# A change to a kernel

A Trainium2 kernel in Tile for eight cores. Each change is traced through the code before it is run; then its result is given, and at the end why.

## The inputs

From the reference program:

~~~python
kernel_name = 'mk_adaln_ffn_d2_seqx_r4_14c0d7'
~~~

The reference program's inputs, by name, type and shape, before any split over the cores:

~~~text
x: bfloat16 [8, 256, 256]
cond_8: bfloat16 [8, 8]
L0_cond_W_base: bfloat16 [256, 256]
L0_cond_b_base: bfloat16 [256]
L0_cond_As: bfloat16 [8, 16, 256]
L0_cond_Bs: bfloat16 [8, 256, 16]
L0_ffn_ln_g: bfloat16 [256]
L0_ffn_ln_b: bfloat16 [256]
L0_ffn_aw1: bfloat16 [256, 1024]
L0_ffn_ab1: bfloat16 [1024]
L0_ffn_aw2: bfloat16 [1024, 256]
L0_ffn_ab2: bfloat16 [256]
L0_ffn_gate_w: bfloat16 [256, 6]
L0_ffn_gate_b: bfloat16 [6]
L0_ffn_ew1: bfloat16 [6, 256, 512]
L0_ffn_eb1: bfloat16 [6, 512]
L0_ffn_ew2: bfloat16 [6, 512, 256]
L0_ffn_eb2: bfloat16 [6, 256]
L0_ffn_gens: bfloat16 [4, 256, 256]
L0_ffn_gc_w: bfloat16 [512, 1]
L0_ffn_gc_b: bfloat16 [1]
L1_cond_weight: bfloat16 [8, 256, 256]
L1_cond_mask: bfloat16 [256, 256]
L1_cond_bias: bfloat16 [256]
L1_ffn_router_w: bfloat16 [256, 14]
L1_ffn_rms_w: bfloat16 [14, 256]
L1_ffn_w1: bfloat16 [14, 256, 512]
L1_ffn_w2: bfloat16 [14, 512, 256]
L1_ffn_rms_w_s: bfloat16 [2, 256]
L1_ffn_w1_s: bfloat16 [2, 256, 512]
L1_ffn_w2_s: bfloat16 [2, 512, 256]
~~~

## The kernel

This version passes the check below.

~~~python
LOG=[]
import concourse.bass as bass
import concourse.tile as tile
from concourse import mybir
from concourse.masks import make_identity
from concourse.kernels.custom_comms.mesh import tile_mesh_allgather_device
F32 = mybir.dt.float32
BF = mybir.dt.bfloat16
AF = mybir.ActivationFunctionType
OP = mybir.AluOpType
GROUPS = [list(range(8))]
SQUARINGS = 3
R177 = 177 ** 0.5
X3 = 2 / 3
X1, X2 = X3 * (1 + R177) / 88, X3 * (1 + R177) / 352
X4, X5 = (-271 + 29 * R177) / (315 * X3), 11 * (-1 + R177) / (1260 * X3)
X6, X7 = 11 * (-9 + R177) / (5040 * X3), (89 - R177) / (5040 * X3 ** 2)
Y2 = (857 - 58 * R177) / 630
ORDER = 'XHwBwVwwwXXXXHHXJJXXHJXHSXXHSRXHHXBwwwXwHwwHwXwwXwBNXHBwHwHwNwwHwHHwwHXIRwHHHwwwwHXfwgHHgXfgHHgXXXXBHgRXgXXXXHXgRsXfXgsXRgfgLgXXgXRXegRGXXRXRRSgSXfgXgXXgXgRXRXRXXfRXgLsXIPgPXgfggRXXsXRLXgRRgsgRRgeSsRfggegXGsggRRePfggsgLsOfePOLgePfggOGgegsOgLegseOgOgfLgTTgLfggTfTLfgTgsLggTTTggTTsTgesgeTTfsgeTTTggesggsgTgxTxegxxexxsTTeTaabUUaxxxcbUGTUUaxcxTTTbxdxTxbUTTTTTTaabxTxxxxxxaTUccabxxaxTcbacxTdUxaddcUbdbcbbcadUxUcUxbddacaxxbUdxUUUUcxxxxdcbdabcUxdaxbaccxbaxaUUbxdxUdxUUacaxxxUxxcbacUxabUUUUbUdcxxdUxUbxxbcaxdaUxxxbUaacbUUddddbxccdbxaxcbacaxddxacbcxbddcdxbacbdcdccdccdcdddddd'
def input_shard_spec():
    return {
        "x": (("core_a", "core_b", "hbm"), None, None),
        "cond_8": (("core_a", "core_b", "hbm"), None),
        "L0_ffn_gens": (("core_a", "core_b"), None, None),
    }
def kernel(tc, ins, outs):
    nc = tc.nc
    out = outs[0]
    ins = {k: v[:] for k, v in ins.items()}
    from contextlib import ExitStack
    with ExitStack() as ctx:
        cst = ctx.enter_context(tc.sbuf_pool(name="cst", bufs=1))
        wrk = ctx.enter_context(tc.sbuf_pool(name="wrk", bufs=2))
        psH = ctx.enter_context(tc.psum_pool(name="psH", bufs=4))
        psO = ctx.enter_context(tc.psum_pool(name="psO", bufs=4))
        class _P:
            def __init__(q,r,n,bufs): q.r=r;q.n=n;q.b=bufs
            def tile(q,*a,**k):
                i0=nc.next_id(); t=q.r.tile(*a,**k); i1=nc.next_id()
                LOG.append(("tile",q.n,k.get("tag") or k.get("name"),k.get("bufs",q.b),k.get("name"),i0,i1)); return t
        cst=_P(cst,"cst",1); wrk=_P(wrk,"wrk",2); psH=_P(psH,"psH",4); psO=_P(psO,"psO",4)
        psM = psO
        def ct(shape, dt, name):
            return cst.tile(shape, dt, name=name, tag=name)
        ident = ct([128, 128], BF, "ident")
        make_identity(nc, ident[:])
        warm = ct([128, 1], F32, "warm")
        nc.vector.memset(warm[:], 0.0)
        wz = ct([128, 512], BF, "wz")
        nc.vector.memset(wz[:], 0.0)
        wer = ct([128, 1], BF, "wer")
        nc.gpsimd.dma_start(out=wer[:], in_=ins["cond_8"][0].unsqueeze(1).to_broadcast([8, 16]).unsqueeze(2))
        r2 = lambda ap: ap.rearrange("(c p) -> c p", p=128)
        g_sb = ct([128, 2, 256], BF, "g_sb")
        nc.sync.dma_start(out=g_sb[:], in_=ins["L0_ffn_gens"][0].rearrange("(c p) f -> p c f", p=128))
        bs_sb = ct([128, 2, 8, 16], BF, "bs_sb")
        nc.scalar.dma_start(out=bs_sb[:, 0], in_=ins["L0_cond_Bs"][:, 0:128, :].rearrange("e o r -> o e r"))
        nc.sync.dma_start(out=bs_sb[:, 1], in_=ins["L0_cond_Bs"][:, 128:256, :].rearrange("e o r -> o e r"))
        x_sb = ct([128, 2, 256], BF, "x_sb")
        nc.scalar.dma_start(out=x_sb[:], in_=ins["x"][0].rearrange("(c p) f -> p c f", p=128))
        wb_sb = ct([128, 2, 256], BF, "wb_sb")
        nc.sync.dma_start(out=wb_sb[:], in_=ins["L0_cond_W_base"].rearrange("(c p) f -> p c f", p=128))
        as_sb = ct([128, 256], BF, "as_sb")
        nc.sync.dma_start(out=as_sb[:], in_=ins["L0_cond_As"].rearrange("e r c -> (e r) c"))
        nc.scalar.activation(warm[:], warm[:], AF.Gelu)
        rowsA = ct([128, 128], BF, "rowsA")
        nc.vector.memset(rowsA[:], 0.0)
        rowb = ct([128, 1280], BF, "rowb")
        nc.vector.memset(rowb[:], 0.0)
        rowsB = ct([128, 128], BF, "rowsB")
        nc.vector.memset(rowsB[:], 0.0)
        eb2p = ct([128, 256], BF, "eb2p")
        nc.vector.memset(eb2p[:], 0.0)
        wp = ct([128, 2, 128], BF, "wp")
        nc.vector.memset(wp[:], 0.0)
        sel0 = ct([128, 128], BF, "sel0")
        nc.vector.memset(sel0[:], 0.0)
        nc.vector.memset(sel0[0:1, :], 1.0)
        gw = ct([128, 2, 6], BF, "gw")
        nc.gpsimd.dma_start(out=gw[:], in_=ins["L0_ffn_gate_w"].rearrange("(c p) e -> p c e", p=128))
        nc.gpsimd.dma_start(out=rowb[0:1, 1024:1030], in_=ins["L0_ffn_gate_b"].unsqueeze(0))
        nc.gpsimd.dma_start(out=rowsB[0:24, :], in_=ins["L0_ffn_eb1"].rearrange("e (c p) -> (e c) p", p=128))
        nc.gpsimd.dma_start(out=eb2p[0:6, :], in_=ins["L0_ffn_eb2"])
        ab2B = ct([128, 256], BF, "ab2B")
        nc.gpsimd.dma_start(out=ab2B[:], in_=ins["L0_ffn_ab2"].partition_broadcast(128))
        cb = ct([128, 8], BF, "cb")
        nc.gpsimd.dma_start(out=cb[:], in_=ins["cond_8"][0].partition_broadcast(128))
        aw1 = ct([128, 2, 1024], BF, "aw1")
        aw2 = ct([128, 8, 256], BF, "aw2")
        ew1 = [ct([128, 2, 512], BF, f"ew1_{e}") for e in range(6)]
        ew2 = [ct([128, 4, 256], BF, f"ew2_{e}") for e in range(6)]
        lw = ct([128, 8, 2, 256], BF, "lw")
        msk = ct([128, 2, 256], BF, "msk")
        w1 = [ct([128, 2, 512], BF, f"w1_{e}") for e in range(16)]
        w2 = [ct([128, 4, 256], BF, f"w2_{e}") for e in range(16)]
        gcB = ct([128, 2, 256], BF, "gcB")
        gcb = ct([128, 1], BF, "gcb")
        rw = ct([128, 2, 14], BF, "rw")
        late = [(rowsB[24:52, :], ins["L1_ffn_rms_w"].rearrange("e (c p) -> (e c) p", p=128)),
                (rowsB[52:56, :], ins["L1_ffn_rms_w_s"].rearrange("e (c p) -> (e c) p", p=128)),
                (gcB[:].rearrange("p a b -> p (a b)"), ins["L0_ffn_gc_w"].rearrange("p o -> (o p)").partition_broadcast(128)),
                (gcb[:], ins["L0_ffn_gc_b"].partition_broadcast(128)),
                (rowb[0:1, 256:512], ins["L1_cond_bias"].unsqueeze(0)),
                (rw[:], ins["L1_ffn_router_w"].rearrange("(c p) e -> p c e", p=128))]
        tiny = [(rowb[0:1, 0:256], ins["L0_cond_b_base"].unsqueeze(0)),
                (rowsA[0:2, :], r2(ins["L0_ffn_ln_g"])),
                (rowsA[2:4, :], r2(ins["L0_ffn_ln_b"])),
                (rowsA[4:12, :], r2(ins["L0_ffn_ab1"])),
                (rowsA[12:14, :], r2(ins["L0_cond_b_base"]))]
        big = []
        for c in range(2):
            big.append((aw1[:, c], ins["L0_ffn_aw1"][c * 128:(c + 1) * 128, :]))
            if c == 0:
                big += [(d, q, 0) for d, q in tiny]
        for c in range(2):
            big.append((aw2[:, 4 * c:4 * c + 4], ins["L0_ffn_aw2"][c * 512:(c + 1) * 512].rearrange("(c p) d -> p c d", p=128)))
        for e in range(6):
            big.append((ew1[e][:], ins["L0_ffn_ew1"][e].rearrange("(c p) h -> p c h", p=128)))
            big.append((ew2[e][:], ins["L0_ffn_ew2"][e].rearrange("(c p) d -> p c d", p=128)))
            if e == 0:
                big += [(d, q, 0) for d, q in late[0:2]]
            if e == 2:
                big += [(d, q, 0) for d, q in late[2:]]
            if e == 4:
                for g in range(4):
                    big.append((lw[:, 2 * g:2 * g + 2], ins["L1_cond_weight"][2 * g:2 * g + 2].rearrange("g (c p) t -> p g c t", p=128)))
                big.append((msk[:], ins["L1_cond_mask"].rearrange("(c p) t -> p c t", p=128)))
        for e in range(16):
            s1 = ins["L1_ffn_w1_s"][e] if e < 2 else ins["L1_ffn_w1"][e - 2]
            s2 = ins["L1_ffn_w2_s"][e] if e < 2 else ins["L1_ffn_w2"][e - 2]
            big.append((w1[e][:], s1.rearrange("(c p) h -> p c h", p=128)))
            big.append((w2[e][:], s2.rearrange("(c p) d -> p c d", p=128)))
        DEPTH = 4
        hist = []
        for dst, src, *tag in big:
            i_ = nc.sync.dma_start(out=dst, in_=src)
            if tag:
                continue
            if len(hist) >= DEPTH:
                tc.add_manual_dep(i_.ins, hist[-DEPTH].ins.name, mybir.DependencyInfo(mybir.DependencyClass.Sync, mybir.DependencyReason.DATA), reason="pace")
            hist.append(i_)
        def mm(o, l, r, s, e):
            nc.tensor.matmul(o, lhsT=l, rhs=r, start=s, stop=e)
        def tps(dst, src):
            nc.tensor.transpose(dst, src, ident[:])
        def copy_v(dst, src):
            nc.vector.tensor_copy(dst, src)
        def copy_s(dst, src):
            nc.scalar.copy(dst, src)
        def transpose256(src, name):
            ps = psM.tile([128, 2, 256], BF, name=name, tag="o")
            for c in range(2):
                for m in range(2):
                    tps(ps[:, c, m * 128:(m + 1) * 128], src[:, m, c * 128:(c + 1) * 128])
            return ps
        sc = 2.0 ** -SQUARINGS
        st = [dict(), dict()]
        core = {}
        def ew(name, tag=None, bufs=1):
            return cst.tile([128, 2, 2, 256], BF, name=name, tag=tag or name, bufs=bufs)
        def sst(o, a, s, b):
            nc.vector.scalar_tensor_tensor(out=o, in0=a, scalar=s, in1=b, op0=OP.mult, op1=OP.add)
        A = ew("A")
        V = ew("V")
        Y, W = (ct([128, 2, 256], BF, n) for n in ("Y", "W"))
        D, B, T2 = (ct([128, 2, 256], F32, n) for n in ("D", "B", "T2"))
        iblk = ct([128, 2, 256], BF, "iblk")
        eall = ct([128, 8, 256], BF, "eall")
        def prod(X, R, name):
            p_ = []
            for m in range(2):
                p_.append(psH.tile([128, 256], F32, name=f"{name}{m}", tag="h"))
                for k in range(2):
                    mm(p_[m][:], X[:, k, 1, m * 128:(m + 1) * 128], R(k), k == 0, k == 1)
                yield
            return p_
        def twin(X, name):
            pt = []
            for m in range(2):
                pt.append(psM.tile([128, 2, 128], BF, name=f"{name}{m}", tag="o"))
                for c in range(2):
                    tps(pt[m][:, c, :], X[:, m, 0, c * 128:(c + 1) * 128])
                yield
            for m in range(2):
                copy_s(X[:, :, 1, m * 128:(m + 1) * 128], pt[m][:])
                yield
        def t_expm():
            nc.vector.tensor_scalar(out=A[:, :, 0], in0=g_sb[:], scalar1=sc, scalar2=None, op0=OP.mult)
            yield
            yield from twin(A, "ps_gT")
            p_ = yield from prod(A, lambda k: A[:, k, 0, :], "ps_a2")
            a2 = ew("a2")
            copy_s(a2[:, 0, 0, :], p_[0][:])
            yield
            copy_s(a2[:, 1, 0, :], p_[1][:])
            yield
            for m in range(2):
                sst(Y[:, m, :], A[:, m, 0, :], X1 / X2, p_[m][:])
                yield
            yield from twin(a2, "ps_a2T")
            p_ = yield from prod(a2, lambda k: Y[:, k, :], "ps_a4")
            for m in range(2):
                sst(V[:, m, 0, :], a2[:, m, 0, :], X3 / X2, p_[m][:])
                yield
            yield from twin(V, "ps_VT")
            sst(T2[:], A[:, :, 0, :], X5 / X6, a2[:, :, 0, :])
            yield
            for m in range(2):
                sst(W[:, m, :], T2[:, m, :], X6 / (X7 * X2), p_[m][:])
                yield
            p_ = yield from prod(V, lambda k: W[:, k, :], "ps_a8")
            sst(D[:], a2[:, :, 0, :], Y2, A[:, :, 0, :])
            yield
            sst(B[:], V[:, :, 0, :], X4 * X2, D[:])
            yield
            E = ew("E0")
            for m in range(2):
                sst(E[:, m, 0, :], p_[m][:], X7 * X2 * X2, B[:, m, :])
                yield
            yield from twin(E, "ps_ET")
            for s in range(SQUARINGS - 1):
                p_ = yield from prod(E, lambda k: E[:, k, 0, :], f"ps_s{s}")
                nE = ew(f"E{s + 1}")
                for m in range(2):
                    sst(nE[:, m, 0, :], E[:, m, 0, :], 2.0, p_[m][:])
                    yield
                yield from twin(nE, f"ps_E{s}T")
                E = nE
            vch, vtr = core["ch"], core["tr"]
            selL = ct([128, 2, 128], BF, "selL")
            selR = ct([128, 2, 256], BF, "selR")
            q_ = ct([128, 256], F32, "q_")
            nc.vector.tensor_copy(selL[:], E[:].rearrange("p k i (c f) -> p k (i c) f", f=128)[:, :, bass.ds((1 - vtr) * 2 + vch, 1), :].rearrange("p k a f -> p k (a f)"))
            nc.vector.tensor_copy(selR[:], E[:, :, bass.ds(vtr, 1), :].rearrange("p k a f -> p k (a f)"))
            yield
            sst(q_[:], E[:].rearrange("p k i f -> p (k i) f")[:, bass.ds(vch * 2 + vtr, 1), :].rearrange("p a f -> p (a f)"), 2.0,
                iblk[:, bass.ds(vch, 1), :].rearrange("p a f -> p (a f)"))
            yield
            pl_ = psH.tile([128, 256], F32, name="ps_last", tag="h")
            for k in range(2):
                mm(pl_[:], selL[:, k, :], selR[:, k, :], k == 0, k == 1)
            yield
            emine = ct([128, 256], BF, "emine")
            nc.vector.tensor_tensor(out=emine[:], in0=pl_[:], in1=q_[:], op=OP.add)
            yield
            tile_mesh_allgather_device(tc, eall[:], emine[:], "R p f -> S p R f", replica_groups=GROUPS)
            yield
        def t_iblk():
            nc.gpsimd.memset(iblk[:], 0.0)
            yield
            for m in range(2):
                nc.gpsimd.tensor_copy(iblk[:, m, m * 128:(m + 1) * 128], ident[:])
            yield
        rr = ct([128, 2, 256], BF, "rr")
        def t_rot():
            def pr(L, R, name):
                p_ = psH.tile([128, 2, 256], F32, name=name, tag="h")
                for m in range(2):
                    for k in range(2):
                        mm(p_[:, m, :], L(k)[:, m * 128:(m + 1) * 128], R(k), k == 0 and m == 0, k == 1 and m == 1)
                return p_
            r01T = ct([128, 2, 256], BF, "r01T")
            r23 = ct([128, 2, 256], BF, "r23")
            a_ = pr(lambda k: eall[:, 2 + k, :], lambda k: eall[:, k, :], "ps_r01")
            yield
            b_ = pr(lambda k: eall[:, 4 + k, :], lambda k: eall[:, 6 + k, :], "ps_r23")
            yield
            copy_v(r01T[:], a_[:])
            yield
            copy_s(r23[:], b_[:])
            yield
            c_ = pr(lambda k: r01T[:, k, :], lambda k: r23[:, k, :], "ps_r")
            yield
            copy_s(rr[:], c_[:])
            yield
        xT = ct([128, 2, 256], BF, "xT")
        weT = ct([128, 2, 256], BF, "weT")
        bsT = ct([128, 256], BF, "bsT")
        wer2 = ct([128, 1], F32, "wer2")
        cpk = ct([128, 16], F32, "cpk")
        cpb = ct([128, 56], F32, "cpb")
        nhalf = ct([128, 1], F32, "nhalf")
        nc.vector.memset(nhalf[:], -0.5)
        mv2 = ct([128, 2, 2], F32, "mv2")
        rstd2 = ct([128, 2], F32, "rstd2")
        py = {}
        def t_res():
            for t in range(2):
                res = ct([128, 256], F32, f"res{t}")
                nc.vector.tensor_tensor(out=res[:], in0=py[t][:], in1=x_sb[:, t, :], op=OP.add)
                st[t]["res"] = res
                yield
        def t_x():
            ps = [psM.tile([128, 256], BF, name=f"ps_xT{c}", tag="o") for c in range(2)]
            for c in range(2):
                for m in range(2):
                    tps(ps[c][:, m * 128:(m + 1) * 128], x_sb[:, m, c * 128:(c + 1) * 128])
            yield
            copy_v(xT[:, 0, :], ps[0][:])
            yield
            copy_s(xT[:, 1, :], ps[1][:])
            yield
        def t_head():
            nc.vector.tensor_scalar(out=wer2[:], in0=wer[:], scalar1=2.0, scalar2=None, op0=OP.mult)
            yield
            ps = psM.tile([128, 2, 128], BF, name="ps_bs", tag="o")
            for c in range(2):
                tps(ps[:, c, :], bs_sb[:, c].rearrange("p e r -> p (e r)"))
            yield
            nc.scalar.mul(bsT[:], ps[:].rearrange("p a b -> p (a b)"), wer2[:])
            yield
            pw_ = [psO.tile([128, 256], F32, name=f"ps_we{c}", tag="o") for c in range(2)]
            for c in range(2):
                for o in range(2):
                    mm(pw_[c][:, o * 128:(o + 1) * 128], wb_sb[:, o, c * 128:(c + 1) * 128], ident[:], o == 0, False)
            yield
            for c in range(2):
                mm(pw_[c][:], as_sb[:, c * 128:(c + 1) * 128], bsT[:], False, True)
            yield
            copy_v(weT[:, 0, :], pw_[0][:])
            yield
            copy_s(weT[:, 1, :], pw_[1][:])
            yield
            z = {}
            for t in range(2):
                ts = slice(t * 128, (t + 1) * 128)
                py[t] = psO.tile([128, 256], F32, name=f"py{t}", tag="o")
                for c in range(2):
                    mm(py[t][:], xT[:, c, ts], weT[:, c, :], c == 0, False)
                mm(py[t][:], sel0[:], rowb[:, 0:256], False, True)
                yield
            for t in range(2):
                bst = wrk.tile([128, 6], F32, name="bst", tag="bst")
                nc.vector.bn_stats(bst[:], py[t][:])
                nc.vector.bn_aggr(mv2[:, t, :], bst[:])
                yield
                nc.vector.tensor_scalar(out=rstd2[:, t:t + 1], in0=mv2[:, t, 1:2], scalar1=1e-5, scalar2=None, op0=OP.add)
                yield
                nc.gpsimd.tensor_tensor(out=rstd2[:, t:t + 1], in0=rstd2[:, t:t + 1], in1=nhalf[:], op=OP.pow)
                yield
            for t in range(2):
                z[t] = wrk.tile([128, 256], BF, name="z", tag="z")
                for c in range(2):
                    nc.vector.tensor_scalar(out=z[t][:, c * 128:(c + 1) * 128], in0=py[t][:, c * 128:(c + 1) * 128], scalar1=mv2[:, t, 0:1], scalar2=rstd2[:, t:t + 1], op0=OP.subtract, op1=OP.mult)
                    yield
                pz = [psM.tile([128, 128], BF, name=f"pz{t}{c}", tag="o") for c in range(2)]
                xn = ct([128, 2, 128], BF, f"xn{t}")
                for c in (0, 1):
                    tps(pz[c][:], z[t][:, c * 128:(c + 1) * 128])
                    yield
                nc.scalar.activation(xn[:, 0, :], pz[0][:], AF.Identity, scale=cpk[:, 0:1], bias=cpk[:, 2:3])
                yield
                nc.vector.tensor_scalar(out=xn[:, 1, :], in0=pz[1][:], scalar1=cpk[:, 1:2], scalar2=cpk[:, 3:4], op0=OP.mult, op1=OP.add)
                st[t]["xn"] = xn
                yield
        cbf = ct([128, 8], F32, "cbf")
        gcbh = ct([128, 1], F32, "gcbh")
        def t_small():
            ps = psM.tile([128, 128], BF, name="ps_rowsA", tag="o")
            tps(ps[:], rowsA[:])
            yield
            copy_v(cpk[:], ps[:, 0:16])
            yield
            ps = psM.tile([128, 128], BF, name="ps_rowsB", tag="o")
            tps(ps[:], rowsB[:])
            yield
            copy_v(cpb[:], ps[:, 0:56])
            yield
            nc.vector.tensor_scalar(out=gcbh[:], in0=gcb[:], scalar1=0.5, scalar2=None, op0=OP.mult)
            yield
        vv = ct([128, 2, 12], BF, "vv")
        kk = ct([128, 3, 6], F32, "kk")
        def hilo(dst, src_f32, n):
            nc.vector.tensor_copy(dst[..., 0:n], src_f32)
            nc.vector.tensor_tensor(out=dst[..., n:2 * n], in0=src_f32, in1=dst[..., 0:n], op=OP.subtract)
        bb = ct([128, 2, 3, 128], BF, "bb")
        def t_bb():
            for c in range(2):
                nc.gpsimd.memset(bb[:, c, 1, :], 1.0)
            yield
            for c in range(2):
                nc.gpsimd.tensor_copy(bb[:, c, 0, :], cpk[:, 12 + c:13 + c].to_broadcast([128, 128]))
                yield
                nc.gpsimd.tensor_copy(bb[:, c, 2, :], cpk[:, 2 + c:3 + c].to_broadcast([128, 128]))
                yield
        def t_router():
            ggf = ct([128, 2, 6], F32, "ggf")
            for c in range(2):
                nc.vector.tensor_scalar(out=ggf[:, c, :], in0=gw[:, c, :], scalar1=cpk[:, c:c + 1], scalar2=None, op0=OP.mult)
            yield
            gg = ct([128, 2, 12], BF, "gg")
            hilo(gg, ggf[:], 6)
            yield
            ps = psM.tile([128, 12], F32, name="ps_u", tag="o")
            for c in range(2):
                mm(ps[:], bs_sb[:, c].rearrange("p e r -> p (e r)"), gg[:, c, :], c == 0, c == 1)
            yield
            uf = ct([128, 6], F32, "uf")
            copy_v(uf[:], ps[:, 0:6])
            nc.vector.tensor_tensor(out=uf[:], in0=uf[:], in1=ps[:, 6:12], op=OP.add)
            yield
            nc.vector.tensor_scalar(out=uf[:], in0=uf[:], scalar1=wer2[:], scalar2=None, op0=OP.mult)
            uu = ct([128, 12], BF, "uu")
            hilo(uu, uf[:], 6)
            yield
            vf = ct([128, 2, 6], F32, "vf")
            ps = psM.tile([128, 2, 12], F32, name="ps_v", tag="o")
            for k in range(2):
                for c in range(2):
                    mm(ps[:, k, :], wb_sb[:, c, k * 128:(k + 1) * 128], gg[:, c, :], c == 0, False)
                mm(ps[:, k, :], as_sb[:, k * 128:(k + 1) * 128], uu[:], False, True)
            yield
            copy_v(vf[:], ps[:, :, 0:6])
            nc.vector.tensor_tensor(out=vf[:], in0=vf[:], in1=ps[:, :, 6:12], op=OP.add)
            yield
            hilo(vv, vf[:], 6)
            yield
            ps = psM.tile([128, 3, 12], F32, name="ps_k", tag="o")
            for j in range(2):
                for c in range(2):
                    mm(ps[:, j, :], bb[:, c, j, :], gg[:, c, :], c == 0, c == 1)
            for c in range(2):
                mm(ps[:, 2, 0:6], bb[:, c, 2, :], gw[:, c, :], c == 0, False)
            mm(ps[:, 2, 0:6], sel0[:], rowb[:, 1024:1030], False, True)
            yield
            copy_v(kk[:], ps[:, :, 0:6])
            nc.vector.tensor_tensor(out=kk[:, 0:2, :], in0=kk[:, 0:2, :], in1=ps[:, 0:2, 6:12], op=OP.add)
            yield
            mv, rstd = mv2, rstd2
            pl = psM.tile([128, 2, 12], F32, name="pl", tag="o")
            for t in range(2):
                for c in range(2):
                    mm(pl[:, t, :], xT[:, c, t * 128:(t + 1) * 128], vv[:, c, :], c == 0, c == 1)
            yield
            bc = lambda ap: ap.unsqueeze(2).to_broadcast([128, 2, 6])
            kb = lambda j: kk[:, j:j + 1, :].to_broadcast([128, 2, 6])
            def tt(o, a, b_, op):
                nc.vector.tensor_tensor(out=o, in0=a, in1=b_, op=op)
            tm2 = ct([128, 2, 6], F32, "ltm2")
            tt(tm2[:], kb(1), bc(mv[:, :, 0]), OP.mult)
            lg = ct([128, 2, 8], F32, "lg0")
            nc.vector.memset(lg[:, :, 6:8], -1e30)
            tt(tm2[:], kb(0), tm2[:], OP.subtract)
            yield
            tmp = ct([128, 2, 6], F32, "ltmp")
            tt(tmp[:], pl[:, :, 0:6], tm2[:], OP.add)
            tt(tmp[:], tmp[:], pl[:, :, 6:12], OP.add)
            yield
            tt(tmp[:], tmp[:], bc(rstd[:]), OP.mult)
            tt(lg[:, :, 0:6], tmp[:], kb(2), OP.add)
            yield
            m8 = ct([128, 2, 8], F32, "m8")
            for t in range(2):
                nc.vector.max(m8[:, t, :], lg[:, t, :])
            yield
            d = ct([128, 2], F32, "d")
            tt(d[:], m8[:, :, 0], m8[:, :, 1], OP.subtract)
            th = ct([128, 2], F32, "th")
            yield
            nc.scalar.activation(th[:], d[:], AF.Tanh, scale=0.5)
            yield
            ge1 = ct([128, 2, 6], F32, "ge1")
            ge2 = ct([128, 2, 6], F32, "ge2")
            tt(ge1[:], lg[:, :, 0:6], bc(m8[:, :, 0]), OP.is_ge)
            tt(ge2[:], lg[:, :, 0:6], bc(m8[:, :, 1]), OP.is_ge)
            yield
            w2_ = ct([128, 2], F32, "w2_")
            nc.vector.tensor_scalar(out=w2_[:], in0=th[:], scalar1=-0.5, scalar2=0.5, op0=OP.mult, op1=OP.add)
            tt(ge1[:], ge1[:], bc(th[:]), OP.mult)
            yield
            wf = ct([128, 2, 6], F32, "wf")
            tt(ge2[:], ge2[:], bc(w2_[:]), OP.mult)
            tt(wf[:], ge1[:], ge2[:], OP.add)
            for t in range(2):
                st[t]["wf"] = wf[:, t, :]
            yield
            copy_v(wp[:, :, 0:6], wf[:])
            yield
            pwT = psM.tile([128, 2, 128], BF, name="pwT", tag="o")
            for t in range(2):
                tps(pwT[:, t, :], wp[:, t, :])
            yield
            wT = ct([128, 2, 128], BF, "wT")
            copy_v(wT[:], pwT[:])
            for t in range(2):
                st[t]["wT"] = wT[:, t, :]
            yield
        ah, macc, hid0, ph, pa, pmo = {}, {}, {}, {}, {}, {}
        for t in range(2):
            ah[t] = ct([128, 8, 128], BF, f"ah{t}")
            macc[t] = ct([128, 256], F32, f"macc{t}")
            st[t]["nb"] = ct([128, 256], BF, f"nb{t}")
        units = [(t, u) for t in range(2) for u in range(2)] + [(t, u) for t in range(2) for u in range(2, 8)]
        def t_f0():
            for t, u in units:
                xn = st[t]["xn"]
                p_ = ph[t, u] = psH.tile([128, 4, 128], F32, name=f"ph{t}{u}", tag="h")
                for j in range(4):
                    for c in range(2):
                        w = aw1[:, c, (u * 4 + j) * 128:(u * 4 + j + 1) * 128] if u < 2 else ew1[u - 2][:, c, j * 128:(j + 1) * 128]
                        mm(p_[:, j, :], w, xn[:, c, :], c == 0, c == 1)
                yield
        def t_g0():
            for t, u in units:
                if u < 2:
                    dst, cols, j0 = ah[t], cpk[:, 4 + u * 4:8 + u * 4], u * 4
                else:
                    dst, cols, j0 = wrk.tile([128, 4, 128], BF, name="hh", tag="hh", bufs=4), cpb[:, (u - 2) * 4:(u - 2) * 4 + 4], 0
                    hid0[t, u] = dst
                for j in range(4):
                    nc.scalar.activation(dst[:, j0 + j, :], ph[t, u][:, j, :], AF.Gelu, bias=cols[:, j:j + 1])
                    yield
        def t_s0():
            for t, u in units:
                S = st[t]
                if u < 2:
                    if u == 0:
                        pa[t] = psO.tile([128, 256], F32, name=f"pa{t}", tag="o")
                    for j in range(4):
                        mm(pa[t][:], ah[t][:, u * 4 + j, :], aw2[:, u * 4 + j, :], u == 0 and j == 0, u == 1 and j == 3)
                    yield
                    continue
                e = u - 2
                po = pmo[t, e] = psO.tile([128, 256], F32, name=f"pmo{t}{e}", tag="o")
                for j in range(4):
                    mm(po[:], hid0[t, u][:, j, :], ew2[e][:, j, :], j == 0, j == 3)
                yield
                if e == 3:
                    pw = pmo[t, 6] = psO.tile([128, 256], F32, name=f"pm{t}", tag="o")
                    mm(pw[:], S["wT"], eb2p[:], True, True)
                    yield
        def t_e0():
            for t, u in units:
                S = st[t]
                if u < 2:
                    if u == 1:
                        S["ab"] = ct([128, 256], F32, f"ab{t}")
                        nc.vector.tensor_tensor(out=S["ab"][:], in0=pa[t][:], in1=ab2B[:], op=OP.add)
                        yield
                    continue
                e = u - 2
                acc = macc[t]
                dst = S["nb"] if e == 5 else acc
                po = pmo[t, e]
                if e == 0:
                    nc.vector.tensor_scalar(out=acc[:], in0=po[:], scalar1=S["wf"][:, 0:1], scalar2=None, op0=OP.mult)
                else:
                    nc.vector.scalar_tensor_tensor(out=dst[:], in0=po[:], scalar=S["wf"][:, e:e + 1], in1=acc[:], op0=OP.mult, op1=OP.add)
                yield
                if e == 3:
                    nc.vector.tensor_tensor(out=acc[:], in0=pmo[t, 6][:], in1=acc[:], op=OP.add)
                    yield
        def t_gate():
            for t in range(2):
                S = st[t]
                ra = ct([128, 256], F32, f"ra{t}")
                nc.gpsimd.tensor_tensor(out=ra[:], in0=S["ab"][:], in1=S["res"][:], op=OP.add)
                S["ra"] = ra
                yield
                la = ct([128, 1], F32, f"la{t}")
                junk = wrk.tile([128, 256], F32, name="laj", tag="laj")
                nc.vector.tensor_tensor_reduce(out=junk[:], in0=S["ab"][:], in1=gcB[:, 0, :], scale=0.5, scalar=gcbh[:], op0=OP.mult, op1=OP.add, accum_out=la[:])
                S["la"] = la
                yield
        wbt = ct([128, 2, 256], BF, "wbt")
        def t_tail(t):
            S = st[t]
            nb = S["nb"]
            pn = psM.tile([128, 2, 128], BF, name=f"pnT{t}", tag="o")
            for c in range(2):
                tps(pn[:, c, :], nb[:, c * 128:(c + 1) * 128])
            yield
            nT = ct([128, 2, 128], BF, f"nT{t}")
            copy_v(nT[:], pn[:])
            yield
            pd = psM.tile([128, 256], F32, name=f"pd{t}", tag="o")
            for c in range(2):
                mm(pd[:], nT[:, c, :], rr[:, c, :], c == 0, c == 1)
            yield
            gl = wrk.tile([128, 1], F32, name="gl", tag="gl")
            gj = wrk.tile([128, 256], F32, name="gj", tag="laj")
            nc.vector.tensor_tensor_reduce(out=gj[:], in0=pd[:], in1=gcB[:, 1, :], scale=0.5, scalar=S["la"][:], op0=OP.mult, op1=OP.add, accum_out=gl[:])
            yield
            th = wrk.tile([128, 1], F32, name="gth", tag="gth")
            nc.scalar.activation(th[:], gl[:], AF.Tanh)
            yield
            df = wrk.tile([128, 256], F32, name="df", tag="df")
            nc.vector.tensor_tensor(out=df[:], in0=pd[:], in1=S["ab"][:], op=OP.subtract)
            yield
            g = wrk.tile([128, 1], F32, name="gg_", tag="gg_")
            nc.vector.tensor_scalar(out=g[:], in0=th[:], scalar1=0.5, scalar2=0.5, op0=OP.mult, op1=OP.add)
            yield
            x1b = wrk.tile([128, 256], BF, name="x1b", tag="x1b")
            nc.vector.scalar_tensor_tensor(out=x1b[:], in0=df[:], scalar=g[:], in1=S["ra"][:], op0=OP.mult, op1=OP.add)
            yield
            px = psM.tile([128, 2, 128], BF, name=f"pxT{t}", tag="o")
            for c in range(2):
                tps(px[:, c, :], x1b[:, c * 128:(c + 1) * 128])
            yield
            x1T = ct([128, 2, 128], BF, f"x1T{t}")
            copy_v(x1T[:], px[:])
            yield
            py = psM.tile([128, 256], F32, name=f"py1{t}", tag="o")
            for c in range(2):
                mm(py[:], x1T[:, c, :], wbt[:, c, :], c == 0, False)
            mm(py[:], sel0[:], rowb[:, 256:512], False, True)
            yield
            junk = wrk.tile([128, 256], BF, name="junk", tag="junk")
            ms = ct([128, 1], F32, f"ms{t}")
            nc.scalar.activation(junk[:], py[:], AF.Square, accum_out=ms[:])
            yield
            nc.vector.tensor_scalar(out=ms[:], in0=ms[:], scalar1=1.0 / 256, scalar2=1.1920929e-07, op0=OP.mult, op1=OP.add)
            yield
            rs = ct([128, 1], F32, f"rs{t}")
            nc.gpsimd.tensor_tensor(out=rs[:], in0=ms[:], in1=nhalf[:], op=OP.pow)
            yield
            z = wrk.tile([128, 256], BF, name="z1", tag="z")
            nc.vector.tensor_scalar(out=z[:], in0=py[:], scalar1=rs[:], scalar2=None, op0=OP.mult)
            yield
            pz = psM.tile([128, 2, 128], BF, name=f"pz1{t}", tag="o")
            for c in range(2):
                tps(pz[:, c, :], z[:, c * 128:(c + 1) * 128])
            yield
            xh = ct([128, 2, 128], BF, f"xh{t}")
            copy_v(xh[:], pz[:])
            S["xh"] = xh
            yield
            x1 = ct([128, 256], F32, f"x1{t}")
            nc.gpsimd.tensor_scalar(out=x1[:], in0=df[:], scalar1=g[:], scalar2=None, op0=OP.mult)
            yield
            nc.gpsimd.tensor_tensor(out=x1[:], in0=x1[:], in1=S["ra"][:], op=OP.add)
            S["x1"] = x1
            yield
            pl = psM.tile([128, 14], F32, name=f"pl1{t}", tag="o")
            for c in range(2):
                mm(pl[:], xh[:, c, :], rw[:, c, :], c == 0, c == 1)
            yield
            sd = wrk.tile([128, 1], F32, name="sd", tag="sd")
            nc.vector.tensor_tensor(out=sd[:], in0=ms[:], in1=rs[:], op=OP.mult)
            yield
            lg = ct([128, 16], F32, f"lg1{t}")
            nc.vector.tensor_scalar(out=lg[:, 0:14], in0=pl[:], scalar1=sd[:], scalar2=None, op0=OP.mult)
            yield
            m8 = wrk.tile([128, 8], F32, name="m81", tag="m8")
            nc.vector.max(m8[:], lg[:, 0:14])
            yield
            copy_v(lg[:, 14:15], m8[:, 1:2])
            yield
            dd = wrk.tile([128, 15], F32, name="dd", tag="dd")
            nc.vector.tensor_scalar(out=dd[:], in0=lg[:, 0:15], scalar1=m8[:, 0:1], scalar2=-0.5, op0=OP.subtract, op1=OP.mult)
            yield
            u = wrk.tile([128, 15], F32, name="u", tag="u")
            nc.scalar.activation(u[:], dd[:], AF.Tanh)
            yield
            den = wrk.tile([128, 15], F32, name="den", tag="den")
            nc.vector.tensor_scalar(out=den[:], in0=u[:], scalar1=1.0, scalar2=None, op0=OP.add)
            yield
            nc.vector.reciprocal(den[:], den[:])
            yield
            num = wrk.tile([128, 15], F32, name="num", tag="num")
            nc.vector.tensor_scalar(out=num[:], in0=u[:], scalar1=-1.0, scalar2=1.0, op0=OP.mult, op1=OP.add)
            yield
            ex = wrk.tile([128, 15], F32, name="ex", tag="ex")
            nc.vector.tensor_tensor(out=ex[:], in0=num[:], in1=den[:], op=OP.mult)
            yield
            zs = wrk.tile([128, 1], F32, name="zs", tag="zs")
            nc.vector.reduce_sum(zs[:], ex[:, 0:14], axis=mybir.AxisListType.X)
            yield
            s1_ = wrk.tile([128, 1], F32, name="s1_", tag="s1_")
            nc.vector.scalar_tensor_tensor(out=s1_[:], in0=zs[:], scalar=1e-9, in1=ex[:, 14:15], op0=OP.mult, op1=OP.add)
            yield
            nc.vector.tensor_scalar(out=s1_[:], in0=s1_[:], scalar1=1.0, scalar2=None, op0=OP.add)
            yield
            nc.vector.reciprocal(s1_[:], s1_[:])
            yield
            mk = wrk.tile([128, 14], F32, name="mk", tag="mk")
            nc.vector.tensor_scalar(out=mk[:], in0=lg[:, 0:14], scalar1=m8[:, 1:2], scalar2=s1_[:], op0=OP.is_ge, op1=OP.mult)
            yield
            wt = ct([128, 14], F32, f"wt{t}")
            nc.vector.tensor_tensor(out=wt[:], in0=mk[:], in1=ex[:, 0:14], op=OP.mult)
            S["wt"] = wt
            yield
        wacc = [ct([128, 2, 256], F32, f"wacc{i}") for i in range(2)]
        tmpw = ct([128, 2, 256], F32, "tmpw")
        def t_lwp():
            nc.gpsimd.tensor_scalar(out=wacc[0][:], in0=lw[:, 0], scalar1=cbf[:, 0:1], scalar2=None, op0=OP.mult)
            yield
            for g in range(1, 3):
                nc.gpsimd.tensor_scalar(out=tmpw[:], in0=lw[:, g], scalar1=cbf[:, g:g + 1], scalar2=None, op0=OP.mult)
                yield
                nc.gpsimd.tensor_tensor(out=wacc[0][:], in0=wacc[0][:], in1=tmpw[:], op=OP.add)
                yield
        def t_lw():
            copy_v(cbf[:], cb[:])
            yield
            nc.vector.tensor_scalar(out=wacc[1][:], in0=lw[:, 3], scalar1=cbf[:, 3:4], scalar2=None, op0=OP.mult)
            yield
            for g in range(4, 8):
                nc.vector.scalar_tensor_tensor(out=wacc[1][:], in0=lw[:, g], scalar=cbf[:, g:g + 1], in1=wacc[1][:], op0=OP.mult, op1=OP.add)
                yield
            nc.vector.tensor_tensor(out=wacc[1][:], in0=wacc[1][:], in1=wacc[0][:], op=OP.add)
            yield
            wbo = ct([128, 2, 256], BF, "wbo")
            nc.vector.tensor_tensor(out=wbo[:], in0=wacc[1][:], in1=msk[:], op=OP.mult)
            yield
            ps = transpose256(wbo, "ps_wbt")
            yield
            copy_s(wbt[:], ps[:])
            yield
        xs, p1, hid1, po1 = {}, {}, {}, {}
        runs = [(t, e) for t in range(2) for e in range(16)]
        def t_xs():
            for t, e in runs:
                k = 52 + e * 2 if e < 2 else 24 + (e - 2) * 2
                xs[t, e] = wrk.tile([128, 2, 128], BF, name="xs", tag="xs", bufs=8)
                xh = st[t]["xh"]
                nc.vector.tensor_scalar(out=xs[t, e][:, 0, :], in0=xh[:, 0, :], scalar1=cpb[:, k:k + 1], scalar2=None, op0=OP.mult)
                yield
                nc.gpsimd.tensor_scalar(out=xs[t, e][:, 1, :], in0=xh[:, 1, :], scalar1=cpb[:, k + 1:k + 2], scalar2=None, op0=OP.mult)
                yield
        def t_f1():
            for t, e in runs:
                p_ = p1[t, e] = psH.tile([128, 4, 128], F32, name=f"p1h{t}{e}", tag="h")
                for j in range(4):
                    for c in range(2):
                        mm(p_[:, j, :], w1[e][:, c, j * 128:(j + 1) * 128], xs[t, e][:, c, :], c == 0, c == 1)
                yield
        def t_g1():
            for t, e in runs:
                hid1[t, e] = wrk.tile([128, 4, 128], BF, name="h1", tag="hh", bufs=4)
                nc.scalar.activation(hid1[t, e][:], p1[t, e][:], AF.Silu)
                yield
        SPLIT = 12
        pieces = [(0, 256, e, 0) for e in range(16)]
        last = [(0, 256, e, 0) for e in range(SPLIT)] + [(h * 128, 128, e, h) for h in range(2) for e in range(SPLIT, 16)]
        seconds = [(0,) + q for q in pieces] + [(1,) + q for q in last]
        def t_s1():
            for t, c0, n, e, h in seconds:
                if e != 1:
                    po1[t, e, h] = psO.tile([128, n], F32, name=f"po{t}{e}{h}", tag="o")
                po = po1[t, 0, h] if e == 1 else po1[t, e, h]
                for j in range(4):
                    mm(po[:], hid1[t, e][:, j, :], w2[e][:, j, c0:c0 + n], e != 1 and j == 0, e >= 1 and j == 3)
                yield
        def t_e1():
            for t, c0, n, e, h in seconds:
                S = st[t]
                cs = slice(c0, c0 + n)
                if e == 0:
                    S["acc"] = ct([128, 256], F32, f"acc{t}")
                    continue
                acc = S["acc"]
                if e == 1:
                    nc.vector.tensor_tensor(out=acc[:], in0=po1[t, 0, h][:], in1=S["x1"][:], op=OP.add)
                else:
                    dst = acc[:, cs] if e < 15 else ct([128, n], BF, f"fin{t}{h}")[:]
                    nc.vector.scalar_tensor_tensor(out=dst, in0=po1[t, e, h][:], scalar=S["wt"][:, e - 2:e - 1], in1=acc[:, cs], op0=OP.mult, op1=OP.add)
                yield
                if e == 15:
                    ev = ct([128, 8, n], BF, f"ev{t}{h}")
                    tile_mesh_allgather_device(tc, ev[:], dst, "R p f -> S p R f", replica_groups=GROUPS)
                    nc.sync.dma_start(out=out[:, t * 128:(t + 1) * 128, cs].rearrange("r p f -> p r f"), in_=ev[:])
                    yield
        def t_pid():
            vp = nc.vector.partition_id()
            core["ch"] = vp % 2
            core["tr"] = (vp // 2 + 1) % 2
            yield
        def t_warm():
            pz_ = psO.tile([128, 512], F32, name="ps_warm", tag="o")
            for n in range(5):
                mm(pz_[:], wz[:, 0:128], wz[:], True, True)
                yield
            pz_ = psO.tile([128, 512], F32, name="ps_warm2", tag="o")
            for n in range(24):
                mm(pz_[:, 0:128], wz[:, 0:128], wz[:, 0:128], True, True)
                yield
        threads = {"X": t_expm(), "O": t_rot(), "H": t_head(), "S": t_small(), "R": t_router(), "f": t_f0(), "g": t_g0(),
                   "s": t_s0(), "e": t_e0(), "G": t_gate(), "T": t_tail(0), "U": t_tail(1), "P": t_lwp(), "L": t_lw(), "x": t_xs(),
                   "a": t_f1(), "b": t_g1(), "c": t_s1(), "d": t_e1(), "V": t_pid(), "J": t_x(), "I": t_iblk(), "B": t_bb(), "N": t_res(), "w": t_warm()}
        def go(lab):
            i0=nc.next_id(); LOG.append(("step",lab,i0)); next(threads[lab]); LOG.append(("end",lab,nc.next_id()))
        with tc.manual_schedule(engines={mybir.EngineType.PE, mybir.EngineType.Activation, mybir.EngineType.DVE, mybir.EngineType.Pool}):
            for lab in ORDER:
                go(lab)
~~~

## The check

Each version is built for the chip and then run in the instruction-level simulator with its race detector on. The run must end, and the outputs must be finite and agree with the reference within bounds. A version can fail by a data race, a semaphore race, a deadlock, NaN or inf, wrong values, a read of memory that it has not written, or a refusal by the build. The simulator fills memory that was never written with NaN and refuses most reads of bytes that still belong to an earlier tile. Tile gives a tile its slot at its first write; tiles of one tag take their slots in the order in which the code first writes them, while other ready work may be reordered; a deadlock over slots is found when the kernel is built.

## Change 1, to the kernel above

~~~diff
--- before.py
+++ after.py
@@ -10,13 +10,14 @@
 OP = mybir.AluOpType
 GROUPS = [list(range(8))]
 SQUARINGS = 3
+WARM = 16
 R177 = 177 ** 0.5
 X3 = 2 / 3
 X1, X2 = X3 * (1 + R177) / 88, X3 * (1 + R177) / 352
 X4, X5 = (-271 + 29 * R177) / (315 * X3), 11 * (-1 + R177) / (1260 * X3)
 X6, X7 = 11 * (-9 + R177) / (5040 * X3), (89 - R177) / (5040 * X3 ** 2)
 Y2 = (857 - 58 * R177) / 630
-ORDER = 'XHwBwVwwwXXXXHHXJJXXHJXHSXXHSRXHHXBwwwXwHwwHwXwwXwBNXHBwHwHwNwwHwHHwwHXIRwHHHwwwwHXfwgHHgXfgHHgXXXXBHgRXgXXXXHXgRsXfXgsXRgfgLgXXgXRXegRGXXRXRRSgSXfgXgXXgXgRXRXRXXfRXgLsXIPgPXgfggRXXsXRLXgRRgsgRRgeSsRfggegXGsggRRePfggsgLsOfePOLgePfggOGgegsOgLegseOgOgfLgTTgLfggTfTLfgTgsLggTTTggTTsTgesgeTTfsgeTTTggesggsgTgxTxegxxexxsTTeTaabUUaxxxcbUGTUUaxcxTTTbxdxTxbUTTTTTTaabxTxxxxxxaTUccabxxaxTcbacxTdUxaddcUbdbcbbcadUxUcUxbddacaxxbUdxUUUUcxxxxdcbdabcUxdaxbaccxbaxaUUbxdxUdxUUacaxxxUxxcbacUxabUUUUbUdcxxdUxUbxxbcaxdaUxxxbUaacbUUddddbxccdbxaxcbacaxddxacbcxbddcdxbacbdcdccdccdcdddddd'
+ORDER = 'XHwwwwwXXXVHJXXHJXJXHXHXHSXHSXHRXwXHwwHNwwHXHwHwXwXXwwwHwwHHHwwwHHXHNHBHHHXIXHfHXXBXgHggSXgfgXfXBRRsggfgsXggXgRXgRSRgBBXfeXRggXRRXgRfXXXSgRXgggLIRsXRGXggRsXggXXXfXeRLXRPgRRgXXfgXPgRXfLsXXgXXXsRXRgfgeLgeggsggggRgXgfgRgseggLPsPseLesOOOPOfeGfOgeggTfLgTLOggTLTTTTLggssTgTggTfeTgGsGTgeTfTsgeTgTesTgeggxxxxxsgxTTTgesaabTeUaxxTcTxxbxxUbUcTUTcxxxadaUbxxxTTbUTaxTTcUxaxTUcxbxbTTTabaxTTxUdaaxbUUdcaUxxdUdUcUxabxUcdUUdcxbcUdxUUbdxxaxUxbaxbccdxxadxxcUcabxbdbcxxabUUaUdbUadaacxcUdxxxxUaxcUbbdUaUxxUbxcxUxxxdUUxcbbxadxacdcadcdcbcbdcaxxbcdxaabddxbcacdabdcdbbccdccdddcccdddddd'
 def input_shard_spec():
     return {
         "x": (("core_a", "core_b", "hbm"), None, None),
@@ -56,12 +57,12 @@
         bs_sb = ct([128, 2, 8, 16], BF, "bs_sb")
         nc.scalar.dma_start(out=bs_sb[:, 0], in_=ins["L0_cond_Bs"][:, 0:128, :].rearrange("e o r -> o e r"))
         nc.sync.dma_start(out=bs_sb[:, 1], in_=ins["L0_cond_Bs"][:, 128:256, :].rearrange("e o r -> o e r"))
+        as_sb = ct([128, 256], BF, "as_sb")
+        nc.sync.dma_start(out=as_sb[:], in_=ins["L0_cond_As"].rearrange("e r c -> (e r) c"))
         x_sb = ct([128, 2, 256], BF, "x_sb")
         nc.scalar.dma_start(out=x_sb[:], in_=ins["x"][0].rearrange("(c p) f -> p c f", p=128))
         wb_sb = ct([128, 2, 256], BF, "wb_sb")
         nc.sync.dma_start(out=wb_sb[:], in_=ins["L0_cond_W_base"].rearrange("(c p) f -> p c f", p=128))
-        as_sb = ct([128, 256], BF, "as_sb")
-        nc.sync.dma_start(out=as_sb[:], in_=ins["L0_cond_As"].rearrange("e r c -> (e r) c"))
         nc.scalar.activation(warm[:], warm[:], AF.Gelu)
         rowsA = ct([128, 128], BF, "rowsA")
         nc.vector.memset(rowsA[:], 0.0)
@@ -505,7 +506,7 @@
                 if u < 2:
                     dst, cols, j0 = ah[t], cpk[:, 4 + u * 4:8 + u * 4], u * 4
                 else:
-                    dst, cols, j0 = wrk.tile([128, 4, 128], BF, name="hh", tag="hh", bufs=4), cpb[:, (u - 2) * 4:(u - 2) * 4 + 4], 0
+                    dst, cols, j0 = wrk.tile([128, 4, 128], BF, name="hh", tag="hh", bufs=6), cpb[:, (u - 2) * 4:(u - 2) * 4 + 4], 0
                     hid0[t, u] = dst
                 for j in range(4):
                     nc.scalar.activation(dst[:, j0 + j, :], ph[t, u][:, j, :], AF.Gelu, bias=cols[:, j:j + 1])
@@ -727,12 +728,13 @@
                 yield
         def t_g1():
             for t, e in runs:
-                hid1[t, e] = wrk.tile([128, 4, 128], BF, name="h1", tag="hh", bufs=4)
+                hid1[t, e] = wrk.tile([128, 4, 128], BF, name="h1", tag="hh", bufs=6)
                 nc.scalar.activation(hid1[t, e][:], p1[t, e][:], AF.Silu)
                 yield
-        SPLIT = 12
+        SPLIT = 11
         pieces = [(0, 256, e, 0) for e in range(16)]
         last = [(0, 256, e, 0) for e in range(SPLIT)] + [(h * 128, 128, e, h) for h in range(2) for e in range(SPLIT, 16)]
+        last.insert(15, last.pop(16))
         seconds = [(0,) + q for q in pieces] + [(1,) + q for q in last]
         def t_s1():
             for t, c0, n, e, h in seconds:
@@ -772,7 +774,7 @@
                 mm(pz_[:], wz[:, 0:128], wz[:], True, True)
                 yield
             pz_ = psO.tile([128, 512], F32, name="ps_warm2", tag="o")
-            for n in range(24):
+            for n in range(WARM):
                 mm(pz_[:, 0:128], wz[:, 0:128], wz[:, 0:128], True, True)
                 yield
         threads = {"X": t_expm(), "O": t_rot(), "H": t_head(), "S": t_small(), "R": t_router(), "f": t_f0(), "g": t_g0(),
~~~

### Trace

1. The hunks.
 - `WARM = 16` is new, and `ORDER` is replaced, which reorders every thread step.
 - The `as_sb` load moves ahead of `x_sb` and `wb_sb`, with the same buffers and the same queue.
 - Tag `hh` goes from `bufs=4` to `bufs=6` at both of its sites, `t_g0` and `t_g1`.
 - `SPLIT` becomes 11, and `last.insert(15, last.pop(16))` reorders the split pieces read by `t_s1` and `t_e1`.
 - `ps_warm2` takes `WARM` matmuls.

2. Load move. `as_sb` is still written before H5 and R6 read it, and Tile draws that edge from the access. Closed.

3. Space. `hh` is [128, 4, 128] BF, 1 KiB per partition, so growth is 2 KiB. The two `hh` sites agree on shape and bufs. The large weights (`w1`, `w2`, `ew1`, `ew2`, `aw1`, `aw2`, `lw`) are about 104 KiB, so the usable 208 KiB is far away.

4. Piece list. With `SPLIT` 11, indices 0..10 are e=0..10 full, 11..15 are e=11..15 h0, and 16..20 are e=11..15 h1. `pop(16)` yields (128,128,11,1), inserted before (0,128,15,0). The tail is 11h0, 12h0, 13h0, 14h0, 11h1, 15h0, 12h1, 13h1, 14h1, 15h1. Each half still goes 11 to 15 in order, and e=10 covers all columns first. `dst` at e=15 is [128,128], as `ev` expects. Both threads walk `seconds`, so keys match.

5. Step counts: does ORDER overrun or starve a generator? `t_warm` yields 5+16=21, and ORDER holds 5, then single and grouped w up to 21. `t_head` needs 27 and the last H comes just after g1. `t_s1` yields 16+21=37. `t_e1` yields 16 for t=0 and 10+10+2=22 for t=1, so 38. The final letters are c37, then `dddddd` as d33 to d38, which is exact.

6. Python-level order, early.
 - V precedes X53, and I2 precedes X54.
 - S2 (`cpk`) precedes R1, and B5 precedes R9.
 - J3 and H7 precede H8, and N1 follows py0.
 - f1 (t=0) follows H21, and f3 (t=1) follows H27.
 - S4 (`cpb`) precedes g17.
 - L1 precedes P1, and P5 precedes L7.
 - R20 precedes e3, and R23 precedes s9.
 - O6 precedes T3, and L10 precedes T11.
 - No name is read before its writer.

7. Tag `o` has four slots. Could a first write need a slot freed only by a later step on an in-order engine?
 - J1: pt1, ps_bs and two xT make 4; X5, H3, J2 and J3 bring it to 0.
 - H9: py0, ps_warm2, pt1 and py1 make 4; X15 frees pt1. py0 ends at H17 with N1 already done, and warm2 ends at w21 before H18.
 - H25: two pz and two twin tiles make 4; H26, X22, X23 and H27 empty them.
 - S3, R3 and s1 make 3; R4, S4 and e1 clear them.
 - The layer-0 tail peaks at 3.
 The count never exceeds 4.

8. Tag `h` has four slots. f4 joins W's successors: ph01, ph10 and a8's first product, 4. g8 frees ph01 before X28, again 4. X38 reaches 4 with f5, f6 and two products, and X39, X40 clear them. f14 reaches 4 with f12, f13 and `ps_r`; g48 and O6 release. In layer 1, a23 is 4 ahead of b19, then `bb` follows. No fifth tile.

9. Layer 1 `o`. U9 makes po02, po03, po04 and px, 4; d2 then frees po02. d2 needs `wt`, and T36 lies just before it. d17 follows U19, and d18 follows U36. c27 reaches 4, then d23 frees e=7.
 End: c28 and c29 (11h0, 12h0), d26, d27, c30, d28, c31 (14h0), c32 (11h1) make 3 live; d29 leaves 2; c33 (15h0) and c34 (12h1) make 4; d30, d31 and d32 leave 1; c35, c36 and c37 make 4, and the d run drains them. Each d finds its po.

10. `hh` at the end. The h1 pass keeps hid1 for e=11..15 alive, five tiles; b32 is written when b28 to b32 are live. Six slots hold that. With four, b32 would have blocked only until c32 (11h1) had read the tile of b28, and c32 does not need b32; this may explain the bufs change. In layer 0 the peak is about 4. `xs` needs at most 6 of 8 slots, since x59 opens tile 30 just before a25.

11. Accumulation. Each psum tile is its own bank, and the skill page on PSUM says `first_mm` clears the bank's bits. The interleaved h0 and h1 groups sit in different tiles, and each group's four matmuls run inside one step. Fewer warm matmuls change no result, for `ps_warm2` is never read. `e != 1 and j == 0` still starts every split piece.

12. Exchanges. The three kinds of `tile_mesh_allgather_device` calls keep their order on all cores: X57, d16, d33, d38. The helper's internals are not printed. The two final gathers are now five d steps apart instead of the earlier spacing, with separate `ev` tiles.

13. Weighing. No fault was met. The riskiest new access is the reuse of `hh` slots under five live halves, closed by `bufs=6` at both sites; next is the four-deep `o` peak at c34, closed by `ddd` before `ccc`. The forecast is a pass.

Verdict before the run: it passes the check (chance of passing: 92 in 100).

### Result

The version was refused by the build.

~~~text
ValueError: Not enough space for pool "wrk" with 18.25 kb per partition, max_allocated=0 in MemoryType.SB. There was 16.28125 kb per partition left
Pool allocated at kernel.py:34
~~~

## Trying a fix

The message says pool `wrk` needs 18.25 kb per partition and 16.28125 kb are left. With two buffers unless stated, `z`, `x1b`, `junk` take 3 kb, `laj` and `df` 4 kb, eight `xs` 4 kb, the small tags 1.25 kb and six `hh` tiles 6 kb: 18.25. With four `hh` the pool took 16.25 and fitted by 32 bytes. `bufs=6` set the fault off; trace step 3 summed only the large weights. A repair that keeps six slots must free at least 1.96875 kb. `cst` holds `A`, `a2`, `E0`, `E1`, `E2` at 2 kb each. `A` and `a2` are last read by the `sst` into `D`, before `E0` is written, so `E1` and `E2` can take their places, which costs no pipelining depth in `wrk`.

~~~diff
--- before.py
+++ after.py
@@ -222,5 +222,5 @@
             for s in range(SQUARINGS - 1):
                 p_ = yield from prod(E, lambda k: E[:, k, 0, :], f"ps_s{s}")
-                nE = ew(f"E{s + 1}")
+                nE = ew(f"E{s + 1}", tag=("A", "a2")[s])
                 for m in range(2):
                     sst(nE[:, m, 0, :], E[:, m, 0, :], 2.0, p_[m][:])
~~~

Two 2 kb tags leave `cst`, so `wrk` should have 20.28125 kb for its 18.25. `SQUARINGS - 1` is 2, so the tuple covers both passes. `E1` and `E2` are first written long after every access of `A` and `a2` in the same generator, so the new slot waits point backwards and cannot close a cycle. The remaining risk is a fault in the new `ORDER` or the piece order that the space refusal hid, such as a slot deadlock. Chance of passing: 88 in 100.

The patched version passed the check.

The pass confirms that the shortage was the fault and that no second one lay behind it. The patch cures the fault: all six `hh` slots stay. It gives up separate storage for `E1` and `E2`, whose first writes now wait for the last uses of `A` and `a2`, all earlier in `t_expm`. Sharing one tag alone would leave 18.28125 kb by the same count; that was not run, nor was the patched version run on a chip.

## Why change 1 failed

The rule comes from the message: a pool must fit in what the pools before it leave in each partition. Tags of one pool placed without `offset=` add up, each at its size times its `bufs`, whether or not their tiles are live together. What protected these lines before the change was the four-slot `hh`. The change adds no `cst` tile, and the `ev` and `fin` shapes do not depend on `SPLIT`, so nothing else in it alters the space.

On a chip. The build refuses this version, so no program exists and nothing reaches a chip.

The trace in hindsight. Step 3 went wrong. It found the right growth, 2 KiB, then added only the large weights, "about 104 KiB", and declared 208 KiB far away.

It left out the rest of `cst`, among it six `ew` tiles of 2 KiB (`A`, `V`, `a2`, `E0` to `E2`), `D`, `B` and `T2` at 2 KiB each, `eall` 4 KiB, the `ev` tiles 8 KiB, `wacc` 4 KiB, `ah` 4 KiB, and the per-`t` F32 tiles. It also left out `wrk` itself. Set against the 208 KiB that the Trainium skill's SBUF page calls usable, the space left in the message means that about 191.7 KiB was already taken.

Step 10's count of five live tiles fits the six slots, and the patched version passed with them. Its remark that four "would have blocked" was not run. Step 12 is wrong where it sets five d steps against an "earlier spacing": before the change the two final gathers fell in d32 and d37, also five apart. The failure does not rest on it. The trace named no second fault, and the runs showed none.

To carry over. When a change raises `bufs` on a tag, sum every tag of every SBUF pool, each at its largest tile times its `bufs` and with the small padded ones included, before closing the space question; in this kernel the version before the change had 32 bytes per partition to spare.
